# A change to a kernel

A Trainium2 kernel in raw Bass. Each change is traced through the code before it is run; then its result is given, and at the end why.

## The inputs

From the reference program:

~~~python
kernel_name = 'mk_dlrm_tower_d1_rec_r8_1a3c7e'
~~~

The reference program's inputs, by name, type and shape:

~~~text
dense_ctx: float32 [1024, 16]
ids: int32 [1024, 32]
tbl_0: float32 [12500, 64]
tbl_1: float32 [1000, 64]
tbl_2: float32 [1250, 64]
tbl_3: float32 [12500, 64]
tbl_4: float32 [1250, 64]
tbl_5: float32 [1250, 64]
tbl_6: float32 [125000, 64]
tbl_7: float32 [1250, 64]
tbl_8: float32 [1250, 64]
tbl_9: float32 [1250, 64]
tbl_10: float32 [1250, 64]
tbl_11: float32 [1250, 64]
tbl_12: float32 [1250, 64]
tbl_13: float32 [125000, 64]
tbl_14: float32 [12500, 64]
tbl_15: float32 [1250, 64]
tbl_16: float32 [125000, 64]
tbl_17: float32 [1250, 64]
tbl_18: float32 [1250, 64]
tbl_19: float32 [1000, 64]
tbl_20: float32 [12500, 64]
tbl_21: float32 [12500, 64]
tbl_22: float32 [12500, 64]
tbl_23: float32 [1000, 64]
tbl_24: float32 [1250, 64]
tbl_25: float32 [1250, 64]
tbl_26: float32 [12500, 64]
tbl_27: float32 [1000, 64]
tbl_28: float32 [1000, 64]
tbl_29: float32 [1000, 64]
tbl_30: float32 [1250, 64]
tbl_31: float32 [1250, 64]
W_top1: float32 [512, 512]
b_top1: float32 [512]
W_top2: float32 [512, 256]
b_top2: float32 [256]
W_top3: float32 [256, 1]
L0_rec_kernel: float32 [64, 496, 64]
~~~

## The kernel

This version passes the check below. Lines that stand in the diff are not repeated here, as marked.

~~~python
import concourse.bass as bass
from concourse import mybir
from contextlib import ExitStack
BATCH, FIELDS, EMBED, DENSE = 1024, 32, 64, 16
# ... lines 5 to 30 stand in the diff
for _k in range(PACKS):
    if _k % GROUP == 0:
        _begin = _at
        for _what, _n in ((1, 2), (3, 6), (2, 4), ("within", 2)):
            COL[_k // GROUP, _what] = slice(_at, _at + _n * EMBED)
            _at += _n * EMBED
        GROUP_COLS.append(slice(_begin, _at))
    _begin = _at
    for _m in range(_k // GROUP * GROUP):
        COL["F", _k, _m] = slice(_at, _at + P)
# ... lines 41 to 113 stand in the diff
def piece_count(q, piece):
    return q * PER_QUARTER + sum(PIECE_BANKS[:piece + 1])
# ... lines 116 to 122 stand in the diff
        out += [("fill", j) for j in before_sums(r + 1) + after_sums(r + 1)]
    return out
PREP_COUNT = {use: n + 1 for n, use in enumerate(prep_uses())}
def turns():
    out = []
    for r, units in enumerate(ORDER):
        out += units
        if piece_after(r):
            out.append(("piece",) + piece_after(r))
    return out + [("piece", QUARTERS - 1, piece) for piece in range(PIECES)]
TURNS = turns()
TURN_OF = {who: a for a, who in enumerate(TURNS)}
def build(nc, ids, tables, kmat, dense, w1, b1, w2, b2, w3, sel, ident, y):
    fp32, i32 = mybir.dt.float32, mybir.dt.int32
    ALU, ACT = mybir.AluOpType, mybir.ActivationFunctionType
    ctx = ExitStack()
    with ctx:
        def sb(name, shape, dt=fp32):
            return ctx.enter_context(nc.sbuf_tensor(name, shape, dt))
        def sem(name):
            return ctx.enter_context(nc.semaphore(name))
        ids_sb = sb("ids_sb", [P, BATCH // P, FIELDS], i32)
        ident_sb = sb("ident_sb", [P, P])
        sel_sb = sb("sel_sb", [P, 62])
        w1_sb = sb("w1_sb", [P, 4, H1])
        w2_sb = sb("w2_sb", [P, H1 // P, H2])
        w3_sb = sb("w3_sb", [P, H2 // P])
# ... lines 150 to 166 stand in the diff
        dense_in = sem("dense_in")
        group_in = [sem(f"group_in{g}") for g in range(GROUPS)]
        k_in = {k: sem(f"k_in{k}") for k in range(GROUP, PACKS)}
        gathered = [sem(f"gathered{s}") for s in range(RING * GROUP)]
        prep_done, prep_copied = sem("prep_done"), sem("prep_copied")
        t_done, prod_done, summed, z_copied = sem("t_done"), sem("prod_done"), sem("summed"), sem("z_copied")
        reduced = sem("reduced")
# ... lines 174 to 195 stand in the diff
                if k >= GROUP:
                    cols = PACK_COLS[k]
                    sp.dma_start(k_sb[:, cols], kmat[:, cols]).then_inc(k_in[k], 16)
# ... lines 199 to 253 stand in the diff
                    act.wait_ge(weights_in, 80)
                for n in range(PIECE_BANKS[piece]):
# ... lines 256 to 318 stand in the diff
                        rows[:, 0:width].unsqueeze(1).broadcast_to([P, 2, width]), ALU.mult)
                if part == 0:
                    against_first(0, 2 * EMBED)
                    against_first(2 * EMBED, 6 * EMBED).then_inc(prod_done, 1)
                else:
                    against_first(0, 4 * EMBED)
                    cells = slice(4 * EMBED, 6 * EMBED)
                    nc.vector.tensor_tensor(
                        out[:, :, cells].rearrange("p n (c w) -> p n c w", c=2),
                        product[:, :, cells].rearrange("p n (c w) -> p n c w", c=2),
# ... lines 329 to 339 stand in the diff
                if a >= TRING:
                    who = TURNS[a - TRING]
                    if who[0] == "piece":
                        pe.wait_ge(layer_copied, piece_count(*who[1:]))
# ... lines 344 to 378 stand in the diff
                            last = against_first(n, pack, begin)
                else:
                    for n in range(2):
                        against_first(n, 2, 0)
                    for c in range(2):
                        for n in range(2):
                            last = within(n, c)
                last.then_inc(t_done, 1)
            def transpose_fill(j):
# ... lines 388 to 442 stand in the diff
                slot = take_turn(TURN_OF["piece", q, piece])
                if piece == 0:
                    pe.wait_ge(z_copied, 2 * q + 2)
                    pe.wait_ge(prep_copied, PREP_COUNT["turn", q])
                    if q == 0:
                        pe.wait_ge(weights_in, 80)
                if piece < 2:
                    for m in (2 * piece, 2 * piece + 1):
                        for part in (3, 0, 1, 2):
                            last = z_part(q, m, part)
                        last.then_inc(layer_done, 1)
                elif piece == 2:
                    for n in range(2):
# ... lines 456 to 490 stand in the diff
            last_layers(QUARTERS - 1)
def kernel(dense_ctx, ids, W_top1, b_top1, W_top2, b_top2, W_top3, L0_rec_kernel, **tables):
    import numpy as np
    import concourse.bacc as bacc
    from concourse.bass_utils import run_bass_kernel_spmd
    def pair(i, j):
        return i * (2 * FIELDS - 1 - i) // 2 + (j - i - 1)
    k_epf = np.ascontiguousarray(np.asarray(L0_rec_kernel).transpose(2, 1, 0))
    w1 = np.asarray(W_top1)
    kmat = np.zeros((P, KCOLS), k_epf.dtype)
    w1_rows = np.zeros((4, P, H1), w1.dtype)
# ... lines 502 to 517 stand in the diff
            for n in range(2):
                rows = slice(n * EMBED, (n + 1) * EMBED)
                for what in packs:
                    begin = COL[g, what].start
                    for f in range(2 if what == "within" else 2 * what):
                        cols = slice(begin + f * EMBED, begin + (f + 1) * EMBED)
                        if what == "within":
                            pack = base + 2 * (2 * n + f)
                            p = pair(pack, pack + 1)
                            kmat[rows, cols] = k_epf[:, p].T if n else k_epf[:, p]
                        else:
                            p = pair(base + f, base + 2 * what + n)
                            kmat[rows, cols] = k_epf[:, p].T
                        w1_rows[3, row] = w1[p]
                        row += 1
    w1_rows[3, GROUPS * GROUP_SUMS:] = w1[PAIRS:]
    def tiles(a):
        a = np.asarray(a)
        return np.ascontiguousarray(a.reshape(-1, P, a.shape[1]).transpose(1, 0, 2))
# ... lines 537 to 543 stand in the diff
        "b2": np.ascontiguousarray(np.asarray(b_top2).reshape(-1, P).T),
        "w3": np.ascontiguousarray(np.asarray(W_top3).reshape(-1, P).T),
        "sel": sel,
        "ident": np.eye(P, dtype=np.float32),
    }
    for f in range(FIELDS):
        arrays[f"tbl_{f}"] = np.ascontiguousarray(tables[f"tbl_{f}"])
    nc = bacc.Bacc("TRN2", target_bir_lowering=False, num_devices=1)
    aps = {n: nc.dram_tensor(n, a.shape, mybir.dt.from_np(a.dtype), kind="ExternalInput").ap()
           for n, a in arrays.items()}
    y = nc.dram_tensor("y", (1, BATCH), mybir.dt.float32, kind="ExternalOutput").ap()
    build(nc, tables=[aps.pop(f"tbl_{f}") for f in range(FIELDS)], y=y, **aps)
    r = run_bass_kernel_spmd(nc, [arrays], core_ids=[0])
    return r.results[0]["y"].reshape(BATCH, 1)
~~~

## The check

Each version is built for the chip and then run in the instruction-level simulator with its race detector on. The run must end, and the outputs must be finite and agree with the reference within bounds. A version can fail by a data race, a semaphore race, a deadlock, NaN or inf, wrong values, a read of memory that it has not written, or a refusal by the build. The simulator fills memory that was never written with NaN and refuses most reads of bytes that still belong to an earlier tile.

## Change 1, to the kernel above

~~~diff
--- before.py
+++ after.py
@@ -5,26 +5,25 @@
 H1, H2 = 512, 256
 P = 128
 PAIRS = FIELDS * (FIELDS - 1) // 2
-QUARTERS = 4
-QB = BATCH // QUARTERS
-BT = QB // P
+TILES = BATCH // P
+QUARTERS = TILES // 2
+QB = 2 * P
 PACKS = FIELDS // 2
 GROUP = 4
 GROUPS = PACKS // GROUP
 GW = 2 * GROUP * EMBED
-W = 2 * QB
-RING = 6
+W = 4 * P
+RING = 12
 XRING = 2 * PACKS
 TRING = 3
-FRING = 8
 ARING = 6
-F_UNITS = [(k, (m, m + 1)) for k in range(GROUP, PACKS) for m in range(0, k // GROUP * GROUP, 2)]
-B_UNITS = [(g, t, part) for g in range(GROUPS) for t in range(BT) for part in range(2)]
+F_UNITS = [(k, j) for k in range(GROUP, PACKS) for j in range(k // GROUP)]
+B_UNITS = [(g, part) for g in range(GROUPS) for part in range(2)]
 NF, NBU = len(F_UNITS), len(B_UNITS)
-BURST = 4
+BURST = 6
+FRING = 2 * BURST
 ROUNDS = NF // BURST
-WHOLE = 8
-LAST = QUARTERS * ROUNDS
+LAST = TILES * ROUNDS
 SUMS = (8, 6)
 GROUP_SUMS = 2 * sum(SUMS)
 COL, GROUP_COLS, PACK_COLS, _at = {}, [], {}, 0
@@ -41,73 +40,81 @@
         _at += P
     PACK_COLS[_k] = slice(_begin, _at)
 KCOLS = _at
-def round_sums(r):
-    banks = [(u, n) for u in range(r * BURST, (r + 1) * BURST) for n in range(2)]
-    if r < WHOLE:
-        return banks
-    return [banks[at + x] + (i,) for at in range(0, len(banks), 2) for i in range(2) for x in range(2)]
-Z_SLOT = {x: (at % 4, 2 * r + at // 4) for r in range(WHOLE) for at, x in enumerate(round_sums(r))}
-Z_SLOT.update({x: (at % 4, 4 * (r - WHOLE) + at // 4) for r in range(WHOLE, ROUNDS)
-               for at, x in enumerate(round_sums(r))})
-def batch_units(r):
-    q, at = divmod(r, ROUNDS)
-    if q == 0:
-        begin = {0: (0, 4), 2: (4, 6), 3: (6, 8), 6: (8, 10), 7: (10, 12), 11: (12, 16)}.get(at, (0, 0))
-    elif q < QUARTERS - 1:
-        begin = (at * NBU // ROUNDS, (at + 1) * NBU // ROUNDS)
-    else:
-        begin = (min(NBU, 2 * at), min(NBU, 2 * at + 2))
-    return [("B", q, u) for u in range(*begin)]
-def order():
+def z_slot(u, n):
+    at = 2 * u + n
+    return at % 3, at // 3
+EARLY = 3
+def units_of(r):
+    t, at = divmod(r, ROUNDS)
+    feature = [("F", t, at * BURST + n) for n in range(BURST)]
+    batch = [[("B", t, 2 * g), ("B", t, 2 * g + 1)] for g in range(GROUPS)]
+    if t < EARLY:
+        out = []
+        for x in feature:
+            k, j = F_UNITS[x[2]]
+            if k % GROUP == 0 and j == 0:
+                out += batch[k // GROUP - 1]
+            out.append(x)
+        return out + (batch[-1] if at == ROUNDS - 1 else [])
+    if t < TILES - 1:
+        return batch[at][:1] + feature[:3] + batch[at][1:] + feature[3:]
+    mine = batch[2 * at] + batch[2 * at + 1] if at < 2 else []
+    return [x for n in range(BURST) for x in mine[n:n + 1] + feature[n:n + 1]]
+ORDER = [units_of(r) for r in range(LAST)]
+COUNT = {unit: n + 1 for n, unit in enumerate(x for units in ORDER for x in units)}
+TILE_DONE = [max(COUNT["F", t, NF - 1], COUNT["B", t, NBU - 1]) for t in range(TILES)]
+FILLS = []
+for _t in range(TILES):
+    for _g in range(GROUPS):
+        _packs = [_t * PACKS + GROUP * _g + _n for _n in range(GROUP)]
+        FILLS += [(_p,) for _p in _packs] if _t < EARLY and _g else [tuple(_packs)]
+FILL_OF = {p: j for j, packs in enumerate(FILLS) for p in packs}
+def fills_before(unit):
+    kind, t, u = unit
+    units = [x for r in range(t * ROUNDS, (t + 1) * ROUNDS) for x in ORDER[r]]
+    at = units.index(unit)
+    first = [FILL_OF[0]] if t == 0 and at == 0 else []
+    if at + 1 < len(units) and units[at + 1][0] == "F":
+        k, j = F_UNITS[units[at + 1][2]]
+        if j == 0:
+            return first + [FILL_OF[t * PACKS + k]]
+    return first
+def fills_due(r):
     out = []
-    for r in range(LAST):
-        q, at = divmod(r, ROUNDS)
-        feature = [("F", q, at * BURST + n) for n in range(BURST)]
-        batch = batch_units(r)
-        if q == 0:
-            out.append(batch + feature)
-        else:
-            out.append([x for n in range(BURST) for x in batch[n:n + 1] + feature[n:n + 1]])
+    for t in range(1, TILES):
+        begin = t * ROUNDS
+        due = (begin,) if t < EARLY else (begin - 1, begin, begin, begin + 1) if t == EARLY else \
+            (begin - 2, begin - 1, begin, begin + 1)
+        out += [FILL_OF[t * PACKS + GROUP * g] for g, x in enumerate(due) if x == r]
     return out
-ORDER = order()
-COUNT = {unit: n + 1 for n, unit in enumerate(x for units in ORDER for x in units)}
-QUARTER_DONE = [max(COUNT["F", q, NF - 1], COUNT["B", q, NBU - 1]) for q in range(QUARTERS)]
-def newest_pack(unit):
-    kind, q, u = unit
-    return q * PACKS + (F_UNITS[u][0] if kind == "F" else B_UNITS[u][0] * GROUP + GROUP - 1)
-FILLS = [(p,) for p in range(PACKS)] + [(p, p + 1) for p in range(PACKS, QUARTERS * PACKS, 2)]
-FILL_OF = {p: j for j, packs in enumerate(FILLS) for p in packs}
-def first_round(j):
-    return min(r for r, units in enumerate(ORDER) for x in units if newest_pack(x) >= FILLS[j][0])
-FIRST_ROUND = [first_round(j) for j in range(len(FILLS))]
-EARLY_ROUNDS = 2
-def fills_before(unit):
-    at = ORDER[0] + ORDER[1]
-    done = max([newest_pack(x) for x in at[:at.index(unit)]], default=-1)
-    return range(done + 1, newest_pack(unit) + 1)
-def sums_after(r):
-    if r < EARLY_ROUNDS:
-        return []
-    if r < ROUNDS:
-        return [(0, u) for u in {10: (), 11: (12, 13)}.get(r, (r + 2,))]
-    own = [(q, u) for kind, q, u in ORDER[r] if kind == "B"]
-    return [(0, 14), (0, 15)] + own if r == ROUNDS else own
-def fills_due(r):
-    return [j for j, packs in enumerate(FILLS)
-            if FIRST_ROUND[j] - (packs[0] >= 2 * PACKS) == r and r >= EARLY_ROUNDS]
 def before_sums(r):
-    return fills_due(r)[:1] if r > 4 else []
+    return fills_due(r)[:1] if r > ROUNDS else []
 def after_sums(r):
     return fills_due(r)[len(before_sums(r)):]
-TURN_ROUND, LAST_TURN_ROUND, PIECE_ROUND = 2, 10, 3
+def sums_within(r, n):
+    return 0 < r < 2 * ROUNDS and ORDER[r][n] == ("F", r // ROUNDS, r % ROUNDS * BURST + 2)
+def halves_after(j):
+    t, k = divmod(FILLS[j][0], PACKS)
+    if k == 0:
+        return [(t - 1, NBU - 2, 0), (t - 1, NBU - 2, 1)] if t else []
+    e = k - GROUP + 1
+    if t and e <= 2:
+        return [(t - 1, NBU - 1, 0), (t - 1, NBU - 1, 1)] if e == 1 else [(t, 0, 0), (t, 0, 1)]
+    return [(t, (e - 1) // 2, (e - 1) % 2)]
+def sums_after(r):
+    if r < EARLY * ROUNDS:
+        return []
+    own = [(t, u) for kind, t, u in ORDER[r] if kind == "B"]
+    return [(EARLY - 1, NBU - 2), (EARLY - 1, NBU - 1)] + own if r == EARLY * ROUNDS else own
+TURN_ROUND, LAST_TURN_ROUND, PIECE_ROUND = 1, 2 * ROUNDS - 1, 2
 PIECES = 4
 PIECE_BANKS = (2, 2, 2, 1)
 PER_QUARTER = sum(PIECE_BANKS)
 def piece_after(r):
-    q, at = divmod(r, ROUNDS)
+    q, at = divmod(r, 2 * ROUNDS)
     return (q - 1, at - PIECE_ROUND) if q and 0 <= at - PIECE_ROUND < PIECES else None
 def turn_after(r):
-    q, at = divmod(r, ROUNDS)
+    q, at = divmod(r, 2 * ROUNDS)
     if q == QUARTERS - 1 and at == LAST_TURN_ROUND:
         return q
     return q - 1 if q and at == TURN_ROUND else None
@@ -116,7 +123,7 @@
 def prep_uses():
     out = []
     for r in range(LAST):
-        if r < EARLY_ROUNDS:
+        if r < EARLY * ROUNDS:
             out += [("fill", j) for unit in ORDER[r] for j in fills_before(unit)]
         if turn_after(r) is not None:
             out.append(("turn", turn_after(r)))
@@ -150,17 +157,17 @@
         b1_sb = sb("b1_sb", [P, H1 // P])
         b2_sb = sb("b2_sb", [P, H2 // P])
         k_sb = sb("k_sb", [P, KCOLS])
-        raw = sb("raw", [P, RING, BT, GW])
-        xt = sb("xt", [P, XRING, QB])
-        prod = sb("prod", [P, FRING, 4, QB])
+        raw = sb("raw", [P, RING, GW])
+        xt = sb("xt", [P, XRING, P])
+        prod = sb("prod", [P, FRING, 2, W])
         prod_a = sb("prod_a", [P, ARING, 2, GW])
-        zb = sb("zb", [P, QUARTERS, BT, P])
+        zb = sb("zb", [P, TILES, P])
         zt = sb("zt", [P, 3, QB])
         zbt = sb("zbt", [P, QB])
         h1 = sb("h1", [P, H1 // P, QB])
         h2 = sb("h2", [P, H2 // P, QB])
         y_sb = sb("y_sb", [1, 2, QB])
-        t_ps = ctx.enter_context(nc.psum_tensor("t_ps", [P, TRING, 4, QB], fp32))
+        t_ps = ctx.enter_context(nc.psum_tensor("t_ps", [P, TRING, 2, W], fp32))
         prep_ps = ctx.enter_context(nc.psum_tensor("prep_ps", [P, W], fp32))
         z_ps = ctx.enter_context(nc.psum_tensor("z_ps", [P, W], fp32))
         ids_in, ident_in, sel_in, weights_in = sem("ids_in"), sem("ident_in"), sem("sel_in"), sem("weights_in")
@@ -174,22 +181,21 @@
         layer_done, layer_copied = sem("layer_done"), sem("layer_copied")
         y_stored = [sem(f"y_stored{n}") for n in range(2)]
         block = ctx.enter_context(nc.Block())
-        def slot_of(q, k):
-            return (q * PACKS + k) % XRING
-        def pack_copied(q, k):
-            return PREP_COUNT["fill", FILL_OF[q * PACKS + k]]
-        def nth(q, u):
-            return q * NBU + u
-        def last_unit(n):
-            q, g = divmod(n, GROUPS)
-            return q, NBU // GROUPS * (g + 1) - 1
+        def slot_of(t, k):
+            return (t * PACKS + k) % XRING
+        def pack_copied(t, k):
+            return PREP_COUNT["fill", FILL_OF[t * PACKS + k]]
+        def nth(t, u):
+            return t * NBU + u
         @block.sync
         def _(sp):
             sp.dma_start(ids_sb[:], ids).then_inc(ids_in, 16)
             sp.dma_start(sel_sb[:], sel).then_inc(sel_in, 16)
             for k in range(PACKS):
-                if k > GROUP:
-                    sp.wait_ge(prep_done, PREP_COUNT["fill", k - GROUP - 1])
+                if k == GROUP + 6:
+                    sp.wait_ge(prep_done, PREP_COUNT["fill", FILL_OF[0]])
+                if k >= 3 * GROUP:
+                    sp.wait_ge(prep_done, PREP_COUNT["fill", FILL_OF[k - 2 * GROUP]])
                 if k % GROUP == 0:
                     cols = GROUP_COLS[k // GROUP]
                     sp.dma_start(k_sb[:, cols], kmat[:, cols]).then_inc(group_in[k // GROUP], 16)
@@ -199,55 +205,52 @@
         @block.gpsimd
         def _(pool):
             pool.wait_ge(ids_in, 16)
-            for p in range(QUARTERS * PACKS):
-                q, k = divmod(p, PACKS)
-                g, at = divmod(k, GROUP)
-                n = q * GROUPS + g
+            for p in range(TILES * PACKS):
+                t, k = divmod(p, PACKS)
+                n, at = divmod(p, GROUP)
                 if n >= RING and at == 0:
-                    pool.wait_ge(prod_done, COUNT[("B",) + last_unit(n - RING)])
+                    pool.wait_ge(prod_done, COUNT["B", (n - RING) // GROUPS, 2 * ((n - RING) % GROUPS) + 1])
                 for f in range(2):
-                    for t in range(BT):
-                        begin = (2 * at + f) * EMBED
-                        nc.gpsimd.indirect_dma_start(
-                            raw[:, n % RING, t, begin:begin + EMBED], None, tables[2 * k + f],
-                            bass.IndirectOffsetOnAxis(ap=ids_sb[:, q * BT + t, 2 * k + f:2 * k + f + 1], axis=0),
-                        ).then_inc(gathered[n % RING * GROUP + at], 16)
+                    begin = (2 * at + f) * EMBED
+                    nc.gpsimd.indirect_dma_start(
+                        raw[:, n % RING, begin:begin + EMBED], None, tables[2 * k + f],
+                        bass.IndirectOffsetOnAxis(ap=ids_sb[:, t, 2 * k + f:2 * k + f + 1], axis=0),
+                    ).then_inc(gathered[n % RING * GROUP + at], 16)
         @block.scalar
         def _(act):
             act.dma_start(ident_sb[:], ident).then_inc(ident_in, 16)
-            act.dma_start(zb[:, :, :, GROUPS * GROUP_SUMS:P], dense).then_inc(dense_in, 16)
+            act.dma_start(zb[:, :, GROUPS * GROUP_SUMS:P], dense).then_inc(dense_in, 16)
             def load_weights():
                 for dst, src in ((w1_sb, w1), (w2_sb, w2), (w3_sb, w3), (b1_sb, b1), (b2_sb, b2)):
                     act.dma_start(dst[:], src).then_inc(weights_in, 16)
             def copy_fill(j):
                 act.wait_ge(prep_done, PREP_COUNT["fill", j])
-                q, n = FILLS[j][0] // PACKS, len(FILLS[j])
-                if q >= 2:
-                    act.wait_ge(prod_done, QUARTER_DONE[q - 2])
+                t, n = FILLS[j][0] // PACKS, len(FILLS[j])
+                if t >= 2:
+                    act.wait_ge(prod_done, TILE_DONE[t - 2])
                 s = FILLS[j][0] % XRING
-                nc.scalar.activation(xt[:, s:s + n, :], prep_ps[:, 0:n * QB], ACT.Copy).then_inc(prep_copied, 1)
+                nc.scalar.activation(xt[:, s:s + n, :], prep_ps[:, 0:n * P], ACT.Copy).then_inc(prep_copied, 1)
             def copy_turned(q):
                 act.wait_ge(prep_done, PREP_COUNT["turn", q])
                 if q:
                     act.wait_ge(layer_done, piece_count(q - 1, 1))
                 nc.scalar.activation(zbt[:], prep_ps[:, 0:QB], ACT.Copy).then_inc(prep_copied, 1)
-            def copy_z(q, tile):
-                act.wait_ge(summed, q * ROUNDS + (ROUNDS if tile else WHOLE))
+            def copy_z(t):
+                q, half = divmod(t, 2)
+                act.wait_ge(summed, (t + 1) * ROUNDS)
                 if q:
                     act.wait_ge(layer_done, piece_count(q - 1, 1))
-                dst, src = (zt[:, 2, :], z_ps[:, 0:QB]) if tile else (zt[:, 0:2, :], z_ps[:])
-                nc.scalar.activation(dst, src, ACT.Copy).then_inc(z_copied, 1)
-            def sum_along(q, u):
-                g, t, part = B_UNITS[u]
-                own = nth(q, u) % ARING
-                act.wait_ge(prod_done, COUNT["B", q, u])
-                col = g * GROUP_SUMS + part * 2 * SUMS[0]
-                for n in range(2):
-                    for f in range(SUMS[part]):
-                        cells = prod_a[:, own, n, f * EMBED:(f + 1) * EMBED]
-                        last = nc.scalar.activation(cells, cells, ACT.Copy, accum_out=zb[:, q, t, col:col + 1])
-                        col += 1
-                last.then_inc(reduced, 1)
+                nc.scalar.activation(zt[:, :, half * P:(half + 1) * P], z_ps[:, 0:3 * P], ACT.Copy).then_inc(z_copied, 1)
+            def sum_half(t, u, n):
+                g, part = B_UNITS[u]
+                own = nth(t, u) % ARING
+                act.wait_ge(prod_done, COUNT["B", t, u])
+                begin = g * GROUP_SUMS + part * 2 * SUMS[0] + n * SUMS[part]
+                for f in range(SUMS[part]):
+                    cells = prod_a[:, own, n, f * EMBED:(f + 1) * EMBED]
+                    last = nc.scalar.activation(cells, cells, ACT.Copy, accum_out=zb[:, t, begin + f:begin + f + 1])
+                if n:
+                    last.then_inc(reduced, 1)
             def copy_layer(q, piece):
                 slot = TURN_OF["piece", q, piece] % TRING
                 if q == 0 and piece == 0:
@@ -256,63 +259,73 @@
                     act.wait_ge(layer_done, piece_count(q, piece) - PIECE_BANKS[piece] + n + 1)
                     if piece < 2:
                         m = 2 * piece + n
-                        nc.scalar.activation(h1[:, m, :], t_ps[:, slot, 2 * n, :], ACT.Relu,
+                        nc.scalar.activation(h1[:, m, :], t_ps[:, slot, n, 0:QB], ACT.Relu,
                                              bias=b1_sb[:, m:m + 1]).then_inc(layer_copied, 1)
                     elif piece == 2:
-                        nc.scalar.activation(h2[:, n, :], t_ps[:, slot, 2 * n, :], ACT.Relu,
+                        nc.scalar.activation(h2[:, n, :], t_ps[:, slot, n, 0:QB], ACT.Relu,
                                              bias=b2_sb[:, n:n + 1]).then_inc(layer_copied, 1)
                     else:
                         if q >= 2:
                             act.wait_ge(y_stored[q % 2], 16 * (q // 2))
-                        nc.scalar.activation(y_sb[:, q % 2, :], t_ps[0:1, slot, 0, :],
+                        nc.scalar.activation(y_sb[:, q % 2, :], t_ps[0:1, slot, 0, 0:QB],
                                              ACT.Copy).then_inc(layer_copied, 1)
                 if piece == PIECES - 1:
                     act.wait_ge(layer_copied, piece_count(q, piece))
                     act.dma_start(y[:, q * QB:(q + 1) * QB], y_sb[:, q % 2, :]).then_inc(y_stored[q % 2], 16)
             for r in range(LAST):
-                if r < EARLY_ROUNDS:
-                    for unit in ORDER[r]:
+                if r < EARLY * ROUNDS:
+                    for n, unit in enumerate(ORDER[r]):
                         for j in fills_before(unit):
                             copy_fill(j)
-                            if j >= GROUP:
-                                sum_along(0, j - GROUP)
+                            for half in halves_after(j):
+                                sum_half(*half)
+                        if sums_within(r, n) and r % ROUNDS == 0:
+                            copy_z(r // ROUNDS - 1)
                 if piece_after(r):
                     copy_layer(*piece_after(r))
                 if turn_after(r) is not None:
                     copy_turned(turn_after(r))
                 for j in before_sums(r + 1):
                     copy_fill(j)
-                if r and r % ROUNDS in (0, WHOLE):
-                    copy_z(*((r // ROUNDS, 0) if r % ROUNDS else (r // ROUNDS - 1, 1)))
+                    if r + 1 < EARLY * ROUNDS:
+                        for half in halves_after(j):
+                            sum_half(*half)
+                if r >= 2 * ROUNDS and r % ROUNDS == 0:
+                    copy_z(r // ROUNDS - 1)
                 for j in after_sums(r + 1):
                     copy_fill(j)
-                if r == ROUNDS // 2:
+                    if r + 1 < EARLY * ROUNDS:
+                        for half in halves_after(j):
+                            sum_half(*half)
+                if r == ROUNDS:
                     load_weights()
-                for q, u in sums_after(r):
-                    sum_along(q, u)
-            copy_z(QUARTERS - 1, 1)
+                for t, u in sums_after(r):
+                    for n in range(2):
+                        sum_half(t, u, n)
+            copy_z(TILES - 1)
             for piece in range(PIECES):
                 copy_layer(QUARTERS - 1, piece)
             for n in range(2):
                 act.wait_ge(y_stored[n], 16 * QUARTERS // 2)
         @block.vector
         def _(dve):
-            def feature_multiply(q, u, r):
-                slot, own, here = TURN_OF["F", q, u] % TRING, u % FRING, slot_of(q, F_UNITS[u][0])
+            def feature_multiply(t, u, r):
+                slot, own, here = TURN_OF["F", t, u] % TRING, (t * NF + u) % FRING, slot_of(t, F_UNITS[u][0])
                 if r >= 2 and u % BURST == 0:
                     dve.wait_ge(summed, r - 1)
-                dve.wait_ge(t_done, COUNT["F", q, u])
-                nc.vector.tensor_tensor(prod[:, own], t_ps[:, slot],
-                                        xt[:, here:here + 1, :].broadcast_to([P, 4, QB]),
+                dve.wait_ge(t_done, COUNT["F", t, u])
+                nc.vector.tensor_tensor(prod[:, own].rearrange("p n (m b) -> p (n m) b", b=P),
+                                        t_ps[:, slot].rearrange("p n (m b) -> p (n m) b", b=P),
+                                        xt[:, here:here + 1, :].broadcast_to([P, 2 * GROUP, P]),
                                         ALU.mult).then_inc(prod_done, 1)
-            def batch_multiply(q, u):
-                g, t, part = B_UNITS[u]
-                out = prod_a[:, nth(q, u) % ARING]
-                product = t_ps[:, TURN_OF["B", q, u] % TRING].rearrange("p (n h) w -> p n (h w)", n=2)
-                rows = raw[:, (q * GROUPS + g) % RING, t, :]
-                if nth(q, u) >= ARING:
-                    dve.wait_ge(reduced, nth(q, u) - ARING + 1)
-                dve.wait_ge(t_done, COUNT["B", q, u])
+            def batch_multiply(t, u):
+                g, part = B_UNITS[u]
+                out = prod_a[:, nth(t, u) % ARING]
+                product = t_ps[:, TURN_OF["B", t, u] % TRING]
+                rows = raw[:, (t * GROUPS + g) % RING, :]
+                if nth(t, u) >= ARING:
+                    dve.wait_ge(reduced, nth(t, u) - ARING + 1)
+                dve.wait_ge(t_done, COUNT["B", t, u])
                 def against_first(begin, width):
                     return nc.vector.tensor_tensor(
                         out[:, :, begin:begin + width], product[:, :, begin:begin + width],
@@ -329,11 +342,11 @@
                         rows[:, EMBED:7 * EMBED].rearrange("p (n c w) -> p n c w", n=2, c=3)[:, :, 0:3:2, :],
                         ALU.mult).then_inc(prod_done, 1)
             for r in range(LAST):
-                for kind, q, u in ORDER[r]:
+                for kind, t, u in ORDER[r]:
                     if kind == "F":
-                        feature_multiply(q, u, r)
+                        feature_multiply(t, u, r)
                     else:
-                        batch_multiply(q, u)
+                        batch_multiply(t, u)
         @block.tensor
         def _(pe):
             def take_turn(a):
@@ -344,35 +357,35 @@
                     else:
                         pe.wait_ge(prod_done, COUNT[who])
                 return a % TRING
-            def feature_transform(q, u):
-                k, ms = F_UNITS[u]
-                slot = take_turn(TURN_OF["F", q, u])
-                pe.wait_ge(prep_copied, pack_copied(q, k))
-                if q == 0:
+            def feature_transform(t, u):
+                k, j = F_UNITS[u]
+                slot = take_turn(TURN_OF["F", t, u])
+                pe.wait_ge(prep_copied, pack_copied(t, k))
+                if t == 0:
                     pe.wait_ge(k_in[k], 16)
-                for i, m in enumerate(ms):
-                    cols, x = COL["F", k, m], slot_of(q, m)
-                    nc.tensor.matmul(t_ps[:, slot, i, :], k_sb[0:EMBED, cols], xt[0:EMBED, x, :], start=True, stop=True)
-                    last = nc.tensor.matmul(t_ps[:, slot, 2 + i, :], k_sb[EMBED:P, cols], xt[EMBED:P, x, :],
-                                            start=True, stop=True)
+                for i in range(GROUP):
+                    cols, x = COL["F", k, GROUP * j + i], slot_of(t, GROUP * j + i)
+                    for n in range(2):
+                        rows = slice(n * EMBED, (n + 1) * EMBED)
+                        last = nc.tensor.matmul(t_ps[:, slot, n, i * P:(i + 1) * P], k_sb[rows, cols], xt[rows, x, :],
+                                                start=True, stop=True)
                 last.then_inc(t_done, 1)
-            def batch_transform(q, u):
-                g, t, part = B_UNITS[u]
-                product = t_ps[:, take_turn(TURN_OF["B", q, u])].rearrange("p (n h) w -> p n (h w)", n=2)
-                pe.wait_ge(prep_copied, pack_copied(q, GROUP * g + GROUP - 1))
-                if q == 0:
+            def batch_transform(t, u):
+                g, part = B_UNITS[u]
+                product = t_ps[:, take_turn(TURN_OF["B", t, u])]
+                pe.wait_ge(prep_copied, pack_copied(t, GROUP * g + GROUP - 1))
+                if t == 0:
                     pe.wait_ge(group_in[g], 16)
                 def against_first(n, pack, begin):
-                    cols = COL[g, pack]
+                    cols, rows = COL[g, pack], slice(n * EMBED, (n + 1) * EMBED)
                     return nc.tensor.matmul(product[:, n, begin:begin + cols.stop - cols.start],
-                                            xt[n * EMBED:(n + 1) * EMBED, slot_of(q, GROUP * g + pack), t * P:(t + 1) * P],
-                                            k_sb[n * EMBED:(n + 1) * EMBED, cols], start=True, stop=True)
+                                            xt[rows, slot_of(t, GROUP * g + pack), :], k_sb[rows, cols],
+                                            start=True, stop=True)
                 def within(n, c):
-                    begin, cell = COL[g, "within"].start + c * EMBED, (4 + c) * EMBED
+                    begin, cell, rows = COL[g, "within"].start + c * EMBED, (4 + c) * EMBED, slice(n * EMBED, (n + 1) * EMBED)
                     return nc.tensor.matmul(product[:, n, cell:cell + EMBED],
-                                            xt[n * EMBED:(n + 1) * EMBED, slot_of(q, GROUP * g + 2 * n + c),
-                                               t * P:(t + 1) * P],
-                                            k_sb[n * EMBED:(n + 1) * EMBED, begin:begin + EMBED], start=True, stop=True)
+                                            xt[rows, slot_of(t, GROUP * g + 2 * n + c), :],
+                                            k_sb[rows, begin:begin + EMBED], start=True, stop=True)
                 if part == 0:
                     for pack, begin in ((1, 0), (3, 2 * EMBED)):
                         for n in range(2):
@@ -388,55 +401,55 @@
                 if PREP_COUNT["fill", j] > 1:
                     pe.wait_ge(prep_copied, PREP_COUNT["fill", j] - 1)
                 for n, p in enumerate(FILLS[j]):
-                    nth_group, at = divmod(p, GROUP)
-                    pe.wait_ge(gathered[nth_group % RING * GROUP + at], 32 * BT * (nth_group // RING + 1))
-                    for t in range(BT):
-                        begin = (n * BT + t) * P
-                        last = nc.tensor.transpose(prep_ps[:, begin:begin + P],
-                                                   raw[:, nth_group % RING, t, at * P:(at + 1) * P], ident_sb[:])
+                    group, at = divmod(p, GROUP)
+                    pe.wait_ge(gathered[group % RING * GROUP + at], 32 * (group // RING + 1))
+                    last = nc.tensor.transpose(prep_ps[:, n * P:(n + 1) * P],
+                                               raw[:, group % RING, at * P:(at + 1) * P], ident_sb[:])
                 last.then_inc(prep_done, 1)
             def turn_sums(q):
                 pe.wait_ge(prep_copied, PREP_COUNT["turn", q] - 1)
-                pe.wait_ge(reduced, (q + 1) * NBU)
+                pe.wait_ge(reduced, 2 * (q + 1) * NBU)
                 if q == 0:
                     pe.wait_ge(dense_in, 16)
-                for t in range(BT):
-                    last = nc.tensor.transpose(prep_ps[:, t * P:(t + 1) * P], zb[:, q, t, :], ident_sb[:])
+                for half in range(2):
+                    last = nc.tensor.transpose(prep_ps[:, half * P:(half + 1) * P], zb[:, 2 * q + half, :], ident_sb[:])
                 last.then_inc(prep_done, 1)
             def feature_sums(r):
-                q, at = divmod(r, ROUNDS)
-                pe.wait_ge(prod_done, COUNT["F", q, at * BURST + BURST - 1])
-                if at == 0 and q:
-                    pe.wait_ge(z_copied, 2 * q)
-                if at == WHOLE:
-                    pe.wait_ge(z_copied, 2 * q + 1)
-                for x in round_sums(at):
-                    u, n = x[:2]
-                    group, pos = Z_SLOT[x]
-                    rows, weights = slice(32 * group, 32 * group + 32), sel_sb[:, 30 - 2 * pos:62 - 2 * pos]
-                    if len(x) == 2:
-                        out, src = z_ps[rows, :], prod[:, u % FRING, 2 * n:2 * n + 2, :]
-                    else:
-                        out, src = z_ps[rows, 0:QB], prod[:, u % FRING, 2 * n + x[2], :]
-                    last = nc.tensor.matmul(out, weights, src, start=(pos == 0), stop=(pos == 15))
+                t, at = divmod(r, ROUNDS)
+                pe.wait_ge(prod_done, COUNT["F", t, at * BURST + BURST - 1])
+                if at == 0 and t:
+                    pe.wait_ge(z_copied, t)
+                three = [(u, n) for u in range(at * BURST, (at + 1) * BURST) for n in range(2)]
+                for x in range(0, len(three), 3):
+                    for u, n in three[x:x + 3]:
+                        group, pos = z_slot(u, n)
+                        weights, src = sel_sb[:, 30 - 2 * pos:62 - 2 * pos], prod[:, (t * NF + u) % FRING, n, :]
+                        nc.tensor.matmul(z_ps[32 * group:32 * group + 32, 0:3 * P], weights, src[:, 0:3 * P],
+                                         start=(pos == 0), stop=(pos == 15))
+                        last = nc.tensor.matmul(z_ps[3 * 32:P, group * P:(group + 1) * P], weights, src[:, 3 * P:W],
+                                                start=(pos == 0 and group == 0), stop=(pos == 15 and group == 2))
                 last.then_inc(summed, 1)
-            def z_part(q, m, part):
+            def z_part(q, m, part, half=None):
                 slot, n = TURN_OF["piece", q, m // 2] % TRING, m % 2
-                z = zt[:, part, :] if part < 3 else zbt[:]
-                return nc.tensor.matmul(t_ps[:, slot, 2 * n, :], w1_sb[:, part, m * P:(m + 1) * P], z,
-                                        start=(part == 3), stop=(part == 2))
+                cols = slice(0, QB) if half is None else slice(half * P, (half + 1) * P)
+                z = zt[:, part, cols] if part < 3 else zbt[:, cols]
+                return nc.tensor.matmul(t_ps[:, slot, n, cols], w1_sb[:, part, m * P:(m + 1) * P], z,
+                                        start=(part == 3), stop=(part == 2 and half != 0))
             def last_layers(q):
                 pe.wait_ge(prep_copied, PREP_COUNT["turn", q])
-                pe.wait_ge(z_copied, 2 * q + 1)
+                pe.wait_ge(z_copied, TILES - 1)
                 for piece in range(2):
                     take_turn(TURN_OF["piece", q, piece])
                     for m in (2 * piece, 2 * piece + 1):
-                        for part in (3, 0, 1):
-                            z_part(q, m, part)
+                        z_part(q, m, 3)
+                        for part in range(3):
+                            z_part(q, m, part, 0)
                 feature_sums(LAST - 1)
-                pe.wait_ge(z_copied, 2 * q + 2)
+                pe.wait_ge(z_copied, TILES)
                 for m in range(H1 // P):
-                    z_part(q, m, 2).then_inc(layer_done, 1)
+                    for part in range(3):
+                        last = z_part(q, m, part, 1)
+                    last.then_inc(layer_done, 1)
                 for piece in range(2, PIECES):
                     layer(q, piece)
             def layer(q, piece):
@@ -456,35 +469,37 @@
                         for t in range(H1 // P):
                             if n == 0:
                                 pe.wait_ge(layer_copied, q * PER_QUARTER + t + 1)
-                            last = nc.tensor.matmul(t_ps[:, slot, 2 * n, :], w2_sb[:, t, n * P:(n + 1) * P], h1[:, t, :],
+                            last = nc.tensor.matmul(t_ps[:, slot, n, 0:QB], w2_sb[:, t, n * P:(n + 1) * P], h1[:, t, :],
                                                     start=(t == 0), stop=(t == H1 // P - 1))
                         last.then_inc(layer_done, 1)
                 else:
                     for t in range(H2 // P):
                         pe.wait_ge(layer_copied, q * PER_QUARTER + H1 // P + t + 1)
-                        last = nc.tensor.matmul(t_ps[0:1, slot, 0, :], w3_sb[:, t:t + 1], h2[:, t, :],
+                        last = nc.tensor.matmul(t_ps[0:1, slot, 0, 0:QB], w3_sb[:, t:t + 1], h2[:, t, :],
                                                 start=(t == 0), stop=(t == H2 // P - 1))
                     last.then_inc(layer_done, 1)
             pe.wait_ge(ident_in, 16)
             for r in range(LAST):
-                for unit in ORDER[r]:
-                    if r < EARLY_ROUNDS:
+                for n, unit in enumerate(ORDER[r]):
+                    if r < EARLY * ROUNDS:
                         for j in fills_before(unit):
                             transpose_fill(j)
-                    kind, q, u = unit
+                    kind, t, u = unit
                     if kind == "F":
-                        feature_transform(q, u)
+                        feature_transform(t, u)
                     else:
-                        batch_transform(q, u)
+                        batch_transform(t, u)
+                    if r == 1 and n == 0:
+                        pe.wait_ge(sel_in, 16)
+                    if sums_within(r, n):
+                        feature_sums(r - 1)
                 if piece_after(r):
                     layer(*piece_after(r))
                 if turn_after(r) is not None:
                     turn_sums(turn_after(r))
                 for j in before_sums(r + 1):
                     transpose_fill(j)
-                if r == 1:
-                    pe.wait_ge(sel_in, 16)
-                if r:
+                if r >= 2 * ROUNDS:
                     feature_sums(r - 1)
                 for j in after_sums(r + 1):
                     transpose_fill(j)
@@ -502,16 +517,16 @@
     sel = np.zeros((P, 62), np.float32)
     sel[:EMBED, 30] = 1
     sel[EMBED:, 31] = 1
-    for u, (k, ms) in enumerate(F_UNITS):
+    for u, (k, j) in enumerate(F_UNITS):
         for n in range(2):
-            for i, m in enumerate(ms):
-                tile = i if (u, n) in Z_SLOT else 2
-                group, pos = Z_SLOT[(u, n) if tile < 2 else (u, n, i)]
-                begin = COL["F", k, m].start
+            group, pos = z_slot(u, n)
+            for i in range(GROUP):
+                begin = COL["F", k, GROUP * j + i].start
+                tile, row = (i, 32 * group + 2 * pos) if i < 3 else (group, 3 * 32 + 2 * pos)
                 for c in range(2):
-                    p = pair(2 * m + n, 2 * k + c)
+                    p = pair(2 * (GROUP * j + i) + n, 2 * k + c)
                     kmat[n * EMBED:(n + 1) * EMBED, begin + c * EMBED:begin + (c + 1) * EMBED] = k_epf[:, p]
-                    w1_rows[tile, 32 * group + 2 * pos + c] = w1[p]
+                    w1_rows[tile, row + c] = w1[p]
     for g in range(GROUPS):
         row, base = g * GROUP_SUMS, 2 * GROUP * g
         for packs in ((1, 3), (2, "within")):
@@ -537,7 +552,7 @@
     arrays = {
         "ids": tiles(ids),
         "kmat": kmat,
-        "dense": tiles(dense_ctx).reshape(P, QUARTERS, BT, DENSE),
+        "dense": tiles(dense_ctx),
         "w1": np.ascontiguousarray(w1_rows.transpose(1, 0, 2)),
         "b1": np.ascontiguousarray(np.asarray(b_top1).reshape(-1, P).T),
         "w2": tiles(W_top2),
~~~

### Trace

1. Hunks in diff order.
- Constants: work goes by tiles of 128 rows (TILES 8), ROUNDS 4, RING 12, BURST 6, FRING 12. ORDER, FILLS, fills_due, halves_after and sums_after are rewritten.
- prep_uses: early span is `EARLY * ROUNDS` = 12 rounds.
- Buffers: raw, xt, prod, zb and t_ps are reshaped.
- SP and Pool: waits on prep_done and prod_done are changed.
- ACT: copy_fill, copy_z and sum_half are new or changed, and so is the main loop.
- DVE: multiply access patterns change.
- PE: transforms, fills, turn_sums, feature_sums, z_part, last_layers and the main loop change.
- Host: weight rows and the dense layout change.

2. Space. Bytes per partition: k_sb has 4·14·64 + 4·(4+8+12)·128 = 15872 columns = 63488. raw 24576, xt 16384, prod 49152, prod_a 24576, zb 4096, zt 3072, zbt 1024, h1 4096, h2 2048, y_sb 2048, w1 8192, w2 4096, ids 1024, ident 512, sel 248, small vectors 32. The sum is 208664 against about 208 KiB. Moreover raw is unchanged, and xt plus prod was 32768+32768 and is now 16384+49152, the same 65536. PSUM is 6 banks for t_ps plus two, which is 8. It fits.

3. Do the z_ps accumulation groups survive? There are 24 units and 48 halves; `z_slot` gives group 0..2 and pos 0..15. Rows 0..95 are one group per quadrant, started at pos 0. Rows 96..127 hold three column ranges, with start only at `pos == 0 and group == 0`. As "PSUM — Partial Sum Buffer" in the Trainium skill says, that start clears the whole bank in that quadrant, so the first writes of groups 1 and 2 overwrite. They come after group 0 in issue order. The host rows match: `3 * 32 + 2 * pos` in tile `group`. This holds.

4. The prod ring. Round r writes six slots last used in round r-2; DVE waits `summed >= r - 1`, which means rounds 0..r-2 are summed. Round 2 waits for 1: feature_sums(0) is issued in round 1 after unit 8. Round 8 waits for 7: feature_sums(6) is issued in round 7. Round 9 waits for 8: feature_sums(7) ends round 8. Ordered, without a cycle.

5. Order of an early tile. Indices in F_UNITS: k=4..7 are 0..3, k=8..11 are 4..11, k=12 is 12..14, k=13 is 15..17, k=14 is 18..20, k=15 is 21..23. Tile 0 round 0 is B0, B1, F0..F3, B2, B3, F4, F5. Before B0 comes fill 0 (packs 0..3), before B1 pack 4, before F0 pack 5, before F1 pack 6, before F2 pack 7, before B3 pack 8, before F5 pack 9. Each pack is filled before its first use. B6 and B7 stand at the end of the tile's last round.

6. Does ACT ever wait for a product too early in tiles 0 and 1? After pack 4, e=1 gives (0,0,0): B0 precedes that fill. Pack 8 gives (0,2,0): B2 precedes it. Pack 12 gives (0,4,0): B4 precedes it. Pack 15 gives (0,5,1). Tile 1's pack 0 is `fills_due(4)`, run at the end of r=3, and gives (0,6,0),(0,6,1): B6 closed round 3, so it is already issued. Pack 4 of tile 1 gives the two halves of B7. These waits can all be met. Tile 2's pack 0 is due at 8, handled at the end of r=7 after B(1,6). Also good.

7. Copies and turns up to there. copy_z(0) stands in r=4 after PE's feature_sums(3) position, and feature_sums(4) waits `z_copied >= 1` in r=5. copy_z(1) is at r=8, feature_sums(8) at r=9. turn_sums(0) at r=9 waits `reduced >= 16`; one increment per unit under `if n:`, and ACT has summed (1,7) in round 8. DVE's `reduced` wait for B(2,0), nth 16, is 11, already given. Piece (0,0) at r=10 waits `z_copied >= 2`, met at r=8.

8. The next fill is tile 3's, where t == EARLY. Its due list is `(begin - 1, begin, begin, begin + 1)` with begin=12: 11, 12, 12, 13. So `fills_due(11)` is the fill of packs 48..51, and `before_sums(11)` returns it, since 11 > ROUNDS. ACT handles it at the end of r=10:
`for j in before_sums(r + 1): copy_fill(j)` followed by `if r + 1 < EARLY * ROUNDS`. With r+1 = 11 < 12 the guard lets halves_after run.
copy_fill itself waits for `TILE_DONE[1]`, which is past.
Which halves come back? `divmod(48, 16)` is (3, 0); k == 0 returns `[(2, NBU - 2, 0), (2, NBU - 2, 1)]`, so B(2,6), both halves.

9. Where is B(2,6)? `batch[-1] if at == ROUNDS - 1` puts it at the end of round 11, after F(2,18)..F(2,23). `sum_half(2, 6, 0)` waits `prod_done >= COUNT["B", 2, 6]`, a count that includes all of round 11's features.
Can PE and DVE reach it with ACT stopped? In round 11, F(2,20) is followed by F(2,21) = (15, 0), so PE runs transpose_fill for pack 47 before F(2,20). Then feature_transform(2, 21) does `pe.wait_ge(prep_copied, pack_copied(2, 15))`. That increment comes only from ACT's copy_fill in its r=11 loop, behind the blocked sum_half. DVE waits on t_done for F(2,21). PE waits on ACT, ACT on DVE, DVE on PE.
No other engine increments prep_copied, and ACT's queue is in order, so the cycle stands on every schedule.

10. Was the sum meant elsewhere? `sums_after(12)` also lists (2,6) and (2,7), so B(2,6) would be reduced twice and `reduced` would run one ahead; but that lies beyond the stop.

11. Remaining places. raw: the Pool wait on the second batch unit of group n-12 covers PE and DVE reads, as the DVE product follows t_done. xt: slot reuse at t>=2 waits for TILE_DONE[t-2]. Feature matmuls for n=0 and n=1 use different row halves and separate banks, so row tiles do not share a bank. z_part in last_layers: part 3 starts the bank over all of QB, and halves 0 and 1 add to disjoint columns after z_copied 7 and 8. SP: waits before packs 10 and 12..15 rest on fill 0 and the fills of packs 4..7, whose K data were requested earlier. No earlier fault appears.

12. Weighing. The one certain fault is the cycle between ACT's sum_half(2, 6, 0) at the end of round 10 and PE's need for pack 47 in round 11. The double reduction of B(2,6) comes later and is never met. No race was found in rounds 0 to 10. The forecast is a hang in the third tile.

Verdict before the run: it deadlocks (chance of passing: 4 in 100).

### Result

The version deadlocked.

~~~text
DeadlockException: Deadlock detected!
simulate(): machine quiescent with 53 timeline(s) still parked — deadlock:
  core 0 I-1323: parked on SemWait { wait: SyncWait { sync_type: semaphore, id: 172, ant_name: Some("prod_done"), wait_mode: sem_ge_imm, wait_value: Some(95), wait_reg: None }, receive_overhead_ns: 8 }
  core 0 I-2403: parked on SemWait { wait: SyncWait { sync_type: semaphore, id: 171, ant_name: Some("t_done"), wait_mode: sem_ge_imm, wait_value: Some(92), wait_reg: None }, receive_overhead_ns: 7 }
[cut]
~~~

## Trying a fix

Steps 8 and 9 found this fault. I-1323 is ACT parked on `prod_done` 95, which is 64 + 31, the count of B(2,6). I-2403 is DVE parked on `t_done` 92, F(2,21). The other parked timelines are cut. `halves_after` must return nothing for fills of tiles from `EARLY` on, since `sums_after(12)` sums both units.

~~~diff
--- before.py
+++ after.py
@@ -96,4 +96,6 @@
 def halves_after(j):
     t, k = divmod(FILLS[j][0], PACKS)
+    if t >= EARLY:
+        return []
     if k == 0:
         return [(t - 1, NBU - 2, 0), (t - 1, NBU - 2, 1)] if t else []
~~~

ACT can now leave round 10 and copy pack 47, so F(2,21) proceeds. B(2,6) and B(2,7) are reduced once each, after round 12. Before that `reduced` stands at 22, and B(3,0) and B(3,1) need only 19 and 20. The turn of quarter 1 needs 32, given by the end of round 15. The main risk is a later fault in tiles 3 to 7, which the run never reached; the printed waits there show no cycle. Chance of passing: 88 in 100.

The patched version passed the check.

The pass confirms that the program runs to its end without the hang, tiles 3 to 7 included; it was not run on a chip. The patch cures the fault: it drops one premature reduction and adds no wait. It gives up no part of the change and keeps the early fill. Testing `FILLS[j][0] // PACKS < EARLY` in the main loop would serve too. The forecast's "never reached" is too broad for tile 3: ACT had already copied packs 48..51.

## Why change 1 failed

The deciding rule comes from the code's waits, with ACT's queue in order ("PSUM — Partial Sum Buffer" in the Trainium skill: strict FIFO). A wait must not stand ahead of the copy that its own producer needs. Before the change, the loop over `before_sums` called only `copy_fill`, and `sum_along` was called from a loop over fills in rounds 0 and 1 alone. On a chip: it would very likely hang too, since no other engine increments `prep_copied`; this was not run.

The trace in hindsight. Steps 8 and 9 decided it, and both hold: the first finds the guard that goes by round, the second closes the cycle.

The double reduction of B(2,6) in step 10 follows from `sums_after(12)` but lay beyond the stop, so it was never run; the patched version lacks it.

To carry over. Where a change interleaves two kinds of work on one in-order engine and guards it by round, take the item prefetched across the boundary, count what its wait needs, and check that the units up to that count need nothing from behind it on the same engine.
